# Rescheduling the hand-over from the convolution phase to the expert phase: channel sums, z transposes, routing and bias preparation

A Trainium2 kernel in raw Bass, reviewed for correctness before it was run.

## The reference

~~~python
import numpy as np
import jax
import jax.numpy as jnp
def _softmax(x, axis=-1):
    return jax.nn.softmax(x, axis=axis)
def _gelu(x):
    return jax.nn.gelu(x, approximate=True)
def _silu(x):
    return jax.nn.silu(x)
def _sigmoid(x):
    return jax.nn.sigmoid(x)
def _layernorm(x, axis=-1, eps=1e-05):
    m = jnp.mean(x, axis=axis, keepdims=True)
    v = jnp.var(x, axis=axis, keepdims=True)
    return (x - m) / jnp.sqrt(v + eps)
def _scatter_add(tgt, idx, src, axis=0):
    return tgt.at[idx].add(src)
def _segment_sum(src, seg, n):
    return jax.ops.segment_sum(src, seg, n)
kernel_name = 'mk_flamingo_gated_d1_seqx_r8_348f5e'
def setup_inputs(seed: int=0):
    np.random.seed(seed)
    _w = jnp.asarray
    def _rec_inputs():
        import jax
        import jax.numpy as jnp
        _rk = jax.random.key(seed)
        x = 0.0003765 + 1 * jax.random.normal(jax.random.fold_in(_rk, 1), (8, 128, 256), jnp.float32)
        _lenS = 128 - jax.random.randint(jax.random.fold_in(_rk, 7), (8,), 0, max(1, 128 // 4) + 1, jnp.int32)
        _lenS2 = 128 - jax.random.randint(jax.random.fold_in(_rk, 8), (8,), 0, max(1, 128 // 4) + 1, jnp.int32)
        _ctx_2048P = jax.random.normal(jax.random.fold_in(_rk, 11), (8, 16, 256), jnp.float32)
        _ctx_2048c = jax.random.dirichlet(jax.random.fold_in(_rk, 511), 0.3 * jnp.ones((16,), jnp.float32), (8, 128))
        _ctx_2048t = jnp.einsum('bsk,bkd->bsd', _ctx_2048c, _ctx_2048P)
        _ctx_2048t = _ctx_2048t * jax.lax.rsqrt(jnp.mean(jnp.square(_ctx_2048t)) + 1e-12) * 0.953939
        ctx_2048 = -0.000292821 + 1.00034 * (_ctx_2048t + 0.3 * jax.random.normal(jax.random.fold_in(_rk, 611), (8, 128, 256), jnp.float32))
        _g = jax.random.normal(jax.random.fold_in(_rk, 9001), (2, 1), jnp.float32)
        _g = jnp.sign(_g) * jnp.maximum(jnp.abs(_g), 1.0) + (_g == 0) * 1.0
        g_xattn = _g[0]
        g_ffn = _g[1]
        return (x, ctx_2048, g_xattn, g_ffn)
    x, ctx_2048, g_xattn, g_ffn = _rec_inputs()
    def _L0_xattn_setup():
        import jax, jax.numpy as jnp
        import numpy as np
        key = jax.random.key(seed)
        k1, k2, k3, k4, k5 = jax.random.split(key, 5)
        B, D_MODEL, L = (2, 128, 256)
        HEAD_DIM = 8
        H = D_MODEL // HEAD_DIM
        return {'k': jax.random.normal(k1, (B, D_MODEL, L), dtype=jnp.float32), 'v': jax.random.normal(k2, (B, D_MODEL, L), dtype=jnp.float32), 'q': jax.random.normal(k3, (B, D_MODEL, L), dtype=jnp.float32), 'ssm_kernel': jax.random.normal(k4, (H, L), dtype=jnp.float32), 'D': jax.random.normal(k5, (H,), dtype=jnp.float32), 'head_dim': HEAD_DIM}
    _L0_xattn_all = _L0_xattn_setup()
    _L0_xattn_in = {k: v for k, v in _L0_xattn_all.items() if k in ('ssm_kernel', 'D')}
    del _L0_xattn_all
    def _L0_ffn_setup():
        import jax, jax.numpy as jnp
        import numpy as np
        B, S, H, E, D, K = (2, 256, 256, 8, 256, 2)
        key = jax.random.key(seed)
        ks = jax.random.split(key, 4)
        return {'x': jax.random.normal(ks[0], (B, S, H), jnp.float32), 'router_w': jax.random.normal(ks[1], (H, E), jnp.float32) / np.sqrt(H).astype(np.float32), 'router_b': jnp.zeros((E,), jnp.float32), 'expert_w': jax.random.normal(ks[2], (E, H, D), jnp.float32) / np.sqrt(H).astype(np.float32), 'expert_b': jnp.zeros((E, D), jnp.float32), 'out_w': jax.random.normal(ks[3], (D, D), jnp.float32) / np.sqrt(D).astype(np.float32), 'out_b': jnp.zeros((D,), jnp.float32)}
    _L0_ffn_all = _L0_ffn_setup()
    _L0_ffn_in = {k: v for k, v in _L0_ffn_all.items() if k in ('router_w', 'router_b', 'expert_w', 'expert_b', 'out_w', 'out_b')}
    del _L0_ffn_all
    return {'x': x, 'ctx_2048': ctx_2048, 'g_xattn': g_xattn, 'g_ffn': g_ffn, 'L0_xattn_ssm_kernel': _L0_xattn_in['ssm_kernel'], 'L0_xattn_D': _L0_xattn_in['D'], 'L0_ffn_router_w': _L0_ffn_in['router_w'], 'L0_ffn_router_b': _L0_ffn_in['router_b'], 'L0_ffn_expert_w': _L0_ffn_in['expert_w'], 'L0_ffn_expert_b': _L0_ffn_in['expert_b'], 'L0_ffn_out_w': _L0_ffn_in['out_w'], 'L0_ffn_out_b': _L0_ffn_in['out_b']}
def reference(x, ctx_2048, g_xattn, g_ffn, L0_xattn_ssm_kernel, L0_xattn_D, L0_ffn_router_w, L0_ffn_router_b, L0_ffn_expert_w, L0_ffn_expert_b, L0_ffn_out_w, L0_ffn_out_b):
    import jax
    import jax.numpy as jnp
    def _L0_xattn_ref(k, v, q, ssm_kernel, D, head_dim):
        import jax, jax.numpy as jnp
        import numpy as np
        B, HD, L = k.shape
        H = HD // head_dim
        fft_size = 2 * L
        k_ = k.reshape(B, H, head_dim, L)
        v_ = v.reshape(B, H, head_dim, L)
        q_ = q.reshape(B, H, head_dim, L)
        kv = jnp.einsum('bhil,bhjl->bijhl', k_, v_)
        kv_f = jnp.fft.rfft(kv, n=fft_size)
        kernel_f = jnp.fft.rfft(ssm_kernel, n=fft_size)
        y = jnp.fft.irfft(kv_f * kernel_f, n=fft_size)[..., :L]
        out = y + kv * D[None, None, None, :, None]
        out = jnp.einsum('bijhl,bhil->bjhl', out, q_)
        out = jnp.transpose(out, (0, 2, 1, 3)).reshape(B, H * head_dim, L)
        return out.astype(k.dtype)
    def _L0_ffn_ref(x, router_w, router_b, expert_w, expert_b, out_w, out_b):
        import jax, jax.numpy as jnp
        import numpy as np
        B, S, H, E, D, K = (2, 256, 256, 8, 256, 2)
        num_experts = expert_w.shape[0]
        router_logits = jnp.einsum('bsh,he->bse', x, router_w) + router_b
        router_probs = jax.nn.softmax(router_logits, axis=-1)
        top_k_probs, top_k_indices = jax.lax.top_k(router_probs, K)
        top_k_probs = top_k_probs / jnp.sum(top_k_probs, axis=-1, keepdims=True)
        onehot = jax.nn.one_hot(top_k_indices, num_experts, dtype=x.dtype)
        gates = jnp.einsum('bsk,bske->bse', top_k_probs, onehot)
        expert_out = jax.nn.gelu(jnp.einsum('bsh,ehd->ebsd', x, expert_w) + expert_b[:, None, None, :])
        combined = jnp.einsum('bse,ebsd->bsd', gates, expert_out)
        return jnp.einsum('bsd,df->bsf', combined, out_w) + out_b
    x = x + jnp.tanh(g_xattn[0]) * _L0_xattn_ref(ctx_2048, ctx_2048, _layernorm(x, axis=-1), L0_xattn_ssm_kernel, L0_xattn_D, 8)
    x = x + jnp.tanh(g_ffn[0]) * _L0_ffn_ref(_layernorm(x, axis=-1), L0_ffn_router_w, L0_ffn_router_b, L0_ffn_expert_w, L0_ffn_expert_b, L0_ffn_out_w, L0_ffn_out_b)
    return x
_drawn_inputs = setup_inputs
def setup_inputs(seed=0):
    import zlib
    import numpy as np
    out = dict(_drawn_inputs(seed))
    spreads = {'L0_ffn_router_b': (0.0, 0.8), 'L0_ffn_expert_b': (0.0, 0.8), 'L0_ffn_out_b': (0.0, 2.0)}
    factors = {'L0_ffn_router_w': 4.349, 'L0_ffn_expert_w': 3.868, 'L0_ffn_out_w': 3.245}
    for name, (base, spread) in spreads.items():
        noise = np.random.default_rng([zlib.crc32(name.encode()), seed]).standard_normal(out[name].shape)
        drawn = base * np.exp(spread * noise) if base else spread * noise
        out[name] = jnp.asarray(drawn.astype(out[name].dtype))
    for name, factor in factors.items():
        out[name] = (out[name] * factor).astype(out[name].dtype)
    return out
~~~

## The kernel before

This version passed the check below.

Parts that the change does not touch are left out, as marked.

~~~python
from contextlib import ExitStack
import concourse.bass as bass
from concourse import mybir
F32 = mybir.dt.float32
F32R = mybir.dt.float32r
U32 = mybir.dt.uint32
ALU = mybir.AluOpType
ACT = mybir.ActivationFunctionType
P = 128
HD = 8
HB = HD // 2
EPS = 1e-5
RING = 4
SLOTS = 6
RAW = 4
LOADS = 4
TOEP = ((0, 1), (1, 3), (4, 4), (8, 4), (12, 4))
BY_VECTOR = (0, 4, 7, 10, 13, 16, 19, 22, 25, 28)
FOLDED = (0, 4)
WARM_UP = (12, 1, 6, 1, 5, 5)
SUMS = (18, 20, 22, 24)
ZTS = (31, 31, 31, 31)
ROUTER_SPLIT = 21
X_SCALES, X1_SCALES = 12, 31
ROUTER_REL = 15
WREL = (13, 17, 21)
EARLY = 3
RAW_SPLITS = (0, 1, 3, 7, 8)
LATE_SUMS = (3, 4, 5, 6)
LATE_ZTS = (11, 11, 12, 12)
LATE_ROUTE = 13
PROJECTION_SPLIT = 6
MIXED = (13, 15, 19, 21, 23, 25, 29)
PROJECTED = 5
def flamingo_kernel(nc, x, ctx_in, g_xattn, g_ffn, ssm_kernel, ssm_d, router_w, router_b, expert_w, expert_b,
                    out_w, out_b, out):
    B, S, L = x.shape
    H = ssm_kernel.shape[0]
    E = expert_w.shape[0]
    C = L // P
    G = 2
    BG = B // G
    CB = C * BG
    ND = HB * HD
    NP = ND + HB
    HX = HD + HB - 1
    BL = B // LOADS
    EP = E // 2
    assert S == P and H * HD == P and L == C * P and C == 2 and E * 4 * L * 4 <= 16 * 2048
    with ExitStack() as stack:
        def sb(name, shape, dt=F32):
            return stack.enter_context(nc.sbuf_tensor(name, shape, dt))
        def sem(name):
            return stack.enter_context(nc.semaphore(name))
        x_t = sb("x_t", [P, B * L])
        ctx_t = sb("ctx_t", [P, B * L])
        q_t = sb("q_t", [P, B * L])
        ctxT_t = sb("ctxT_t", [P, G * H * HX * CB])
        qT_t = sb("qT_t", [P, G * H * HX * CB])
        kv_t = sb("kv_t", [P, SLOTS * CB * NP])
        toep_t = sb("toep_t", [P, H * L])
        zq_t = sb("zq_t", [P, G * CB * HD * P])
        w_hi_t = sb("w_hi_t", [P, C * E * L], F32R)
        w_lo_t = sb("w_lo_t", [P, C * E * L], F32R)
        zT_hi_t = sb("zT_hi_t", [P, B * C * P], F32R)
        zT_lo_t = sb("zT_lo_t", [P, B * C * P], F32R)
        wlast_t = sb("wlast_t", [P, E * L])
        mix_t = sb("mix_t", [P, BG * L])
        mixT_hi_t = sb("mixT_hi_t", [P, 2 * C * P], F32R)
        mixT_lo_t = sb("mixT_lo_t", [P, 2 * C * P], F32R)
        ow_hi_t = sb("ow_hi_t", [P, C * L], F32R)
        ow_lo_t = sb("ow_lo_t", [P, C * L], F32R)
        ow_t = sb("ow_t", [P, C * L])
        obias = sb("obias", [P, L])
        rw_t = sb("rw_t", [P, C * E])
        rwlast = sb("rwlast", [P, E])
        rw_hi = sb("rw_hi", [P, C * E], F32R)
        rw_lo = sb("rw_lo", [P, C * E], F32R)
        ident = sb("ident", [P, P])
        dcol = sb("dcol", [H, 1])
        gains = sb("gains", [P, 2])
        tgains = sb("tgains", [P, 2])
        halfg = sb("halfg", [P, 2])
        neghalf = sb("neghalf", [P, BG])
        stats = sb("stats", [P, BG * 6])
        mv = sb("mv", [P, BG * 2])
        negmean = sb("negmean", [P, 2 * B])
        sumsq = sb("sumsq", [P, 2 * B])
        vareps = sb("vareps", [P, 2 * B])
        rstd = sb("rstd", [P, 2 * B])
        shift = sb("shift", [P, 2 * B])
        qscale = sb("qscale", [P, B])
        junk = sb("junk", [P, 2 * L])
        topi = sb("topi", [P, BG * 8], U32)
        top = sb("top", [P, BG * 8])
        gap = sb("gap", [P, BG])
        tgap = sb("tgap", [P, BG])
        gate2 = sb("gate2", [P, 2 * BG])
        eids = sb("eids", [P, E])
        lesser_t = sb("lesser_t", [P, BG * E])
        gates_t = sb("gates_t", [P, B * E])
        scratch = nc.dram_tensor("kpad_dram", [H, L + P], F32, kind="Internal").ap()
# ... lines 103 to 132 left out
        ring = [stack.enter_context(nc.psum_tensor(f"ring{i}", [P, 512], F32)) for i in range(RING)]
        red = [stack.enter_context(nc.psum_tensor(f"red{i}", [P, 512], F32)) for i in range(2)]
        zbank = stack.enter_context(nc.psum_tensor("zbank", [P, 512], F32))
        obank = stack.enter_context(nc.psum_tensor("obank", [P, 512], F32))
# ... lines 137 to 222 left out
        BLOCKS = [(b, k) for k in range(EP) for b in range(BG)] + [(b, k) for b in range(BG, B) for k in range(EP)]
# ... lines 224 to 311 left out
        def _(pool):
# ... lines 313 to 351 left out
            for n in range(2 * H):
# ... lines 353 to 366 left out
                for i in due(WREL, n - 4):
                    weights_low(i)
                if n == ZTS[0] - 1:
                    pool.wait_ge(queries_transposed, LOADS)
                    pool.memset(qv[:, :, L - 1:L], 1.0).then_inc(ones_ready, 1)
# ... lines 372 to 393 left out
        def _(act):
# ... lines 395 to 420 left out
                               accum_out=sumsq[:, n:n + 1]).then_inc(squares_ready, 1)
            def queries(i):
                act.wait_ge(shifts_ready, 1)
                for b in range(BL * i, BL * (i + 1)):
                    act.activation(backwards(q_t, B * L, b * L), xn[:, b, :].rearrange("p (c n) -> p c n", c=C),
                                   ACT.Identity, scale=qscale[:, b:b + 1],
                                   bias=shift[:, b:b + 1]).then_inc(late_queries_ready, 1)
            def split_weights(e):
                act.wait_ge(weights_relative, e + 1)
                act.activation(w_hi[:, :, e, :], raw[:, e % RAW], ACT.Copy).then_inc(weights_high_ready, 1)
            def projection_high():
                act.wait_ge(out_weights_in, 16)
                act.activation(ow_hi_t[:, :], ow_t[:, :], ACT.Copy).then_inc(out_weights_high_ready, 1)
            def normalise(b):
                if b % BG == 0:
                    act.wait_ge(shifts_ready, 2 + b // BG)
                    act.wait_ge(ones_ready, 1)
                act.activation(qv[:, b, 0:L - 1], xv[:, b, 0:L - 1], ACT.Identity, scale=rstd[:, B + b:B + b + 1],
                               bias=shift[:, B + b:B + b + 1]).then_inc(z_ready, 1)
            def z_high(b):
                act.wait_ge(zT_ready, b + 1)
                act.activation(zT_hi[:, b].rearrange("p c n -> p (c n)"), zbanks[b % 2][:, 0:L],
                               ACT.Copy).then_inc(z_high_ready, 1)
            def route(g):
                act.wait_ge(logits_ready, g + 1)
                act.activation(lgT_sb[:, :], red[0][0:E, :], ACT.Copy).then_inc(logits_evacuated, 1)
            def half_gains():
                act.wait_ge(tanh_ready, 1)
                act.activation(halfg[:, 0:1], tgains[:, 1:2], ACT.Copy, scale=0.5).then_inc(half_gains_ready, 1)
                act.activation(halfg[:, 1:2], tgains[:, 1:2], ACT.Copy, scale=-0.5).then_inc(half_gains_ready, 1)
            def scale_bias():
                act.wait_ge(out_bias_in, 16)
                act.activation(obias[:, :], obias[:, :], ACT.Identity, scale=tgains[:, 1:2]).then_inc(bias_scaled, 1)
            def route_gates(g):
                act.wait_ge(gap_ready, g + 1)
                act.activation(tgap[:, :], gap[:, :], ACT.Tanh, scale=0.5).then_inc(gap_tanh_ready, 1)
                act.wait_ge(gap_tanh_ready, g + 1)
                act.wait_ge(half_gains_ready, 2)
                if g:
                    act.wait_ge(gates_ready, g)
                for k in range(2):
                    act.activation(gate2[:, BG * k:BG * (k + 1)], tgap[:, :], ACT.Identity, scale=halfg[:, k:k + 1],
                                   bias=halfg[:, 0:1]).then_inc(gate_pair_ready, 1)
            def activate(n):
                for e, m in ((0, 1), (1, 1)) if n == len(BLOCKS) - 1 else ((0, 2),):
                    act.wait_ge(experts_ready, n + e + 1)
                    y = ring[(n + e) % RING][:, 0:L * m]
                    act.activation(y, y, ACT.Gelu_apprx_tanh).then_inc(gelu_ready, 1)
            def mixed(b):
                act.wait_ge(mixture_transposed, b + 1)
                if b >= 2:
                    act.wait_ge(projected, b - 1)
                act.activation(mixT_hi[:, b % 2], obank[:, 0:C * P], ACT.Copy).then_inc(mixture_high_ready, 1)
            for c in range(C):
                evacuate(ctxT, red, context_transposed, 0, c, context_evacuated)
            act.wait_ge(gains_in, 32)
            act.activation(tgains[:, :], gains[:, :], ACT.Tanh).then_inc(tanh_ready, 1)
            half_gains()
            for c in range(C):
                evacuate(ctxT, red, context_transposed, 1, c, context_evacuated)
            evacuate(qT, (zbank, obank), queries_transposed, 0, 0, act_queries_evacuated)
            for b in range(BG, B):
                statistics(b)
            for i in range(2, LOADS):
                queries(i)
            split_weights(0)
            for c in range(C):
                evacuate(qT, (zbank, obank), queries_transposed, 1, c, act_queries_evacuated)
            split_weights(1)
            split_weights(2)
            statistics(B)
            statistics(B + 1)
            statistics(B + 2)
            statistics(B + 3)
            normalise(0)
            normalise(1)
            for b in range(BG):
                z_high(b)
                if b + 2 < BG:
                    normalise(b + 2)
            route(0)
            scale_bias()
            projection_high()
            for j, (b, k) in enumerate(BLOCKS):
                activate(j)
                for i in due(LATE_SUMS, j - 1):
                    statistics(B + BG + i)
                for i in due(RAW_SPLITS, j):
                    split_weights(len(WREL) + i)
                if j == 1:
                    route_gates(0)
                if j == LATE_ZTS[0] - 2:
                    normalise(BG)
                    normalise(BG + 1)
                if j == LATE_ZTS[0] - 1:
                    normalise(BG + 2)
                    normalise(BG + 3)
                for i in due(LATE_ZTS, j):
                    z_high(BG + i)
                if j == LATE_ROUTE:
                    route(1)
                if j == LATE_ROUTE + 2:
                    route_gates(1)
                for i in due(MIXED, j):
                    mixed(i)
            act.wait_ge(mixture_transposed, B)
            act.activation(last_mixT[:, 0:P], obank[:, 0:P], ACT.Copy).then_inc(mixture_high_ready, 1)
        @block.tensor
        def _(pe):
            pe.wait_ge(identity_ready, 1)
            def warm_up(n, bank):
                for _ in range(n):
                    pe.transpose(bank[:, 0:P], ident[:, :], ident[:, :])
            def transposed(src, banks, produced, i):
                for c in range(C):
                    for b in range(BL * i, BL * (i + 1)):
                        last = pe.transpose(banks[c][:, :].rearrange("p (n b) -> p n b", b=BG)[:, :, b % BG],
                                            src[:, b, P * c:P * (c + 1)], ident[:, :])
                last.then_inc(produced, 1)
            def context(i):
                pe.wait_ge(context_in[i], 16)
                if i >= 2:
                    pe.wait_ge(context_evacuated, 4)
                transposed(cv, red, context_transposed, i)
            def queries(i):
                if i < 2:
                    pe.wait_ge(first_queries_ready, BL * (i + 1))
                else:
                    pe.wait_ge(late_queries_ready, BL * (i - 1))
                if i >= 2:
                    pe.wait_ge(act_queries_evacuated, 2)
                    pe.wait_ge(dve_queries_evacuated, 2)
                transposed(qv, (zbank, obank), queries_transposed, i)
            def ring_free(n):
                last = n - RING
                if last >= 2 * H:
                    pe.wait_ge(mixed_in, 2 * (last - 2 * H + 1))
                elif last >= 0:
                    pe.wait_ge(read_out, last + 1)
            def convolve(n):
                g, h = divmod(n, H)
                for i, (first, _) in enumerate(TOEP):
                    if n == first:
                        pe.wait_ge(toeplitz_in[i], 16)
                if by_vector(n):
                    pe.wait_ge(dve_products_ready, BY_VECTOR.index(n) + 1)
                else:
                    pe.wait_ge(pool_products_ready, n + 1 - sum(by_vector(m) for m in range(n)))
                ring_free(n)
                y = ring[n % RING][:, 0:NP * CB].rearrange("p (n a) -> p n a", a=CB)
                src = kv[:, n % SLOTS]
                first, second = slice(0, BG), slice(BG, CB)
                within, past = toep[:, h, P:2 * P], toep[:, h, 0:P]
                pe.matmul(y[:, :, first], within, src[:, :, first], start=True, stop=True)
                pe.matmul(y[:, :, second], past, src[:, :, first], start=True, stop=False)
                pe.matmul(y[:, :, second], within, src[:, :, second], start=False, stop=True).then_inc(convolved, 1)
            def sum_channels(b):
                g = b // BG
                if b % BG == 0:
                    pe.wait_ge(read_out, (g + 1) * H)
                if b >= 2:
                    pe.wait_ge(x1_ready, b - 1)
                if b == BG:
                    pe.wait_ge(logits_evacuated, 1)
                if b == BG + 1:
                    pe.wait_ge(indices_ready, 1)
                if g:
                    pe.wait_ge(dve_folded, 2)
                    pe.wait_ge(pool_folded, 2)
                slots = [i for i in range(HD) if not HB <= i < HB + FOLDED[g]]
                for c in range(C):
                    for i in slots:
                        last = pe.matmul(red[b % 2][:, P * c:P * (c + 1)], zq[:, g, i, :, BG * c + b % BG], ident[:, :],
                                         is_transpose=True, start=(i == 0), stop=(i == slots[-1]))
                last.then_inc(summed, 1)
            def z_transposed(b):
                pe.wait_ge(z_ready, b + 1)
                if b >= 2:
# ... lines 599 to 603 left out
                last.then_inc(zT_ready, 1)
            def route_logits(g):
                pe.wait_ge(router_split_ready, 2)
                pe.wait_ge(z_low_ready, BG * (g + 1))
                pe.wait_ge(x1_ready, BG * (g + 1))
                own = slice(BG * g, BG * (g + 1))
                for c in range(C):
                    for n, (w, z) in enumerate(((rw_hi, zT_hi), (rw_hi, zT_lo), (rw_lo, zT_hi))):
                        last = pe.matmul(red[0][0:E, :], w[:, E * c:E * (c + 1)], z[:, own, c, :],
                                         start=(c == 0 and n == 0), stop=(c == C - 1 and n == 2))
                last.then_inc(logits_ready, 1)
            def route_rows(g):
                pe.wait_ge(logits_evacuated, g + 1)
                for b in range(BG):
                    last = pe.transpose(red[1][:, E * b:E * (b + 1)], lgT_sb[:, P * b:P * (b + 1)], ident[0:E, 0:E])
                last.then_inc(logit_rows_ready, 1)
            def experts(n, b, k):
                ring_free(2 * H + n)
                h = ring[n % RING]
                if b == 0:
                    pe.wait_ge(weights_low_ready, 2 * k + 2)
                for e, m in ((0, 1), (1, 1)) if n == len(BLOCKS) - 1 else ((0, 2),):
                    if e:
                        h = ring[(n + 1) % RING]
                        pe.wait_ge(mixed_in, 2 * (n + 2 - RING))
                    y = h[:, 0:L * m]
                    for c in range(C):
                        hi, lo = zT_hi[:, b, c, :], zT_lo[:, b, c, :]
                        whi = w_hi[:, c, 2 * k + e:2 * k + e + m, :].rearrange("p e n -> p (e n)")
                        wlo = w_lo[:, c, 2 * k + e:2 * k + e + m, :].rearrange("p e n -> p (e n)")
                        pe.matmul(y, hi, whi, start=(c == 0), stop=False)
                        pe.matmul(y, hi, wlo, start=False, stop=False)
                        last = pe.matmul(y, lo, whi, start=False, stop=(c == C - 1))
                    last.then_inc(experts_ready, 1)
            def mix_transposed(b):
                pe.wait_ge(mixed_in, added(b, EP - 1))
                if b:
                    pe.wait_ge(mixture_low_ready, b)
                else:
                    pe.wait_ge(act_queries_evacuated, LOADS - 1)
                for c in range(C):
                    last = pe.transpose(obank[:, P * c:P * (c + 1)], mix[:, b % BG, P * c:P * (c + 1)], ident[:, :])
                last.then_inc(mixture_transposed, 1)
            def last_mixture():
                pe.wait_ge(mixture_low_ready, B - 1)
                for c in range(C):
                    pe.wait_ge(mixed_in, 2 * len(BLOCKS) + c)
                    pe.transpose((obank, red[1])[c][:, 0:P], mix[:, (B - 1) % BG, P * c:P * (c + 1)],
                                 ident[:, :]).then_inc(mixture_transposed, 1)
                pe.wait_ge(y_ready, B - 1)
                pe.wait_ge(mixture_high_ready, B)
                pe.matmul(zbank[:, 0:L], last_mixT[:, 0:P], ow[:, 0, :], start=True, stop=False)
                pe.wait_ge(mixture_low_ready, B)
                pe.matmul(zbank[:, 0:L], last_mixT[:, P:2 * P], ow[:, 1, :], start=False,
                          stop=True).then_inc(projected, 1)
            def project(b):
                if b == 0:
                    pe.wait_ge(out_weights_low_ready, 1)
                    pe.wait_ge(gates_ready, 2)
                if b:
                    pe.wait_ge(y_ready, b)
                pe.wait_ge(mixture_low_ready, b + 1)
                for c in range(C):
                    hi, lo = mixT_hi[:, b % 2, P * c:P * (c + 1)], mixT_lo[:, b % 2, P * c:P * (c + 1)]
                    pe.matmul(zbank[:, 0:L], hi, ow_hi[:, c, :], start=(c == 0), stop=False)
                    pe.matmul(zbank[:, 0:L], hi, ow_lo[:, c, :], start=False, stop=False)
                    last = pe.matmul(zbank[:, 0:L], lo, ow_hi[:, c, :], start=False, stop=(c == C - 1))
                last.then_inc(projected, 1)
            warm_up(WARM_UP[0], ring[RING - 1])
            for i in range(LOADS):
                context(i)
                warm_up(WARM_UP[i + 1], ring[RING - 1])
            for n in range(2 * H):
                convolve(n)
                if n == 0:
                    queries(0)
                    queries(1)
                if n == 14:
                    queries(2)
                if n == 15:
                    queries(3)
                for i in due(SUMS, n):
                    sum_channels(i)
                for i in due(ZTS, n):
                    z_transposed(i)
            route_logits(0)
            for j, (b, k) in enumerate(BLOCKS):
                experts(j, b, k)
                for i in due(LATE_SUMS, j):
                    sum_channels(BG + i)
                for i in due(LATE_ZTS, j):
                    z_transposed(BG + i)
                if j == 0:
                    route_rows(0)
                if j == LATE_ROUTE:
                    route_logits(1)
                if j == LATE_ROUTE + 1:
                    route_rows(1)
                for i in due(MIXED, j - PROJECTED):
                    project(i)
                for i in due(MIXED, j):
                    mix_transposed(i)
            project(B - 2)
            warm_up(WARM_UP[-1], red[0])
            last_mixture()
        @block.vector
        def _(dve):
            def statistics(b):
                dve.bn_stats(stats[:, 6 * b:6 * (b + 1)], xn[:, b, :]).then_inc(row_stats_ready, 1)
                dve.wait_ge(row_stats_ready, b + 1)
                dve.bn_aggr(mvv[:, b, :], stats[:, 6 * b:6 * (b + 1)]).then_inc(moments_ready, 1)
            def query_scales():
                dve.wait_ge(inverse_std_ready, 1)
                dve.wait_ge(tanh_ready, 1)
                dve.tensor_scalar(qscale[:, 0:BG], rstd[:, 0:BG], tgains[:, 0:1], None,
                                  ALU.mult).then_inc(first_query_scales_ready, 1)
            def evacuate_queries():
                dve.wait_ge(queries_transposed, 2)
                src = obank[:, :].rearrange("p (h i b) -> p h i b", h=H, i=HD)
                own = qT[:, 0, :, :, BG:CB]
                dve.tensor_copy(own[:, :, 0:HD], src).then_inc(dve_queries_evacuated, 1)
                dve.tensor_copy(own[:, :, HD:HX], src[:, :, 0:HX - HD]).then_inc(dve_queries_evacuated, 1)
            def queries(i):
                dve.wait_ge(first_query_scales_ready, 1)
                for b in range(BL * i, BL * (i + 1)):
                    dve.tensor_scalar(backwards(q_t, B * L, b * L), xn[:, b, :].rearrange("p (c n) -> p c n", c=C),
                                      mvv[:, b, 0:1], qscale[:, b:b + 1], ALU.subtract,
                                      ALU.mult).then_inc(first_queries_ready, 1)
            def query_products(n):
                g, h = divmod(n, H)
                if h == 0:
                    dve.wait_ge(act_queries_evacuated, 4 * g + 2)
                    dve.wait_ge(dve_queries_evacuated, 2)
                dve.wait_ge(convolved, n + 1)
                y = ring[n % RING][:, 0:NP * CB]
                pairs = y[:, 0:ND * CB].rearrange("p (d i a) -> p d i a", d=HB, i=HD)
                far = y[:, ND * CB:NP * CB].rearrange("p (i a) -> p i a", i=HB)
                q = qT[:, g, h]
                def terms(first, outer, inner, count):
                    at = (g * HD * P + h + first) * CB
                    return bass.AP(zq_t, at, [[G * CB * HD * P, P], *outer, [inner * CB, count], [1, CB]])
                dve.tensor_tensor(terms(HB * P, [[P * CB, HB]], H, HD), pairs,
                                  windows(qT_t, g, h).rearrange("p d (i a) -> p d i a", i=HD), ALU.mult)
                dve.tensor_tensor(terms(H, [[(P + H) * CB, HB - 1]], H, HD), pairs[:, 1:HB],
                                  q[:, 0:HD].unsqueeze(1).to_broadcast([P, HB - 1, HD, CB]), ALU.mult)
                dve.tensor_tensor(terms(0, [], P + H, HB), far, q[:, HB:HD], ALU.mult)
                dve.tensor_tensor(terms((HB - 1) * P + HB * H, [], H, HB), far, q[:, 0:HB],
                                  ALU.mult).then_inc(read_out, 1)
            def residual(b):
                dve.wait_ge(summed, b + 1)
                dve.wait_ge(x_rows_in[b], 16)
                row = xv[:, b, :].rearrange("p (c n) -> p c n", c=C)
                dve.tensor_tensor(row, backwards(red[b % 2], 512, 0), row, ALU.add).then_inc(x1_ready, 1)
            def z_low(b):
                dve.wait_ge(z_high_ready, b + 1)
                dve.tensor_tensor(zT_lo[:, b].rearrange("p c n -> p (c n)"), zbanks[b % 2][:, 0:L],
                                  zT_hi[:, b].rearrange("p c n -> p (c n)").bitcast(F32),
                                  ALU.subtract).then_inc(z_low_ready, 1)
            def projection_low():
                dve.wait_ge(out_weights_high_ready, 1)
                dve.tensor_tensor(ow_lo_t[:, :], ow_t[:, :], ow_hi_t[:, :].bitcast(F32),
                                  ALU.subtract).then_inc(out_weights_low_ready, 1)
            def mix_low(b):
                dve.wait_ge(mixture_high_ready, b + 1)
                dve.tensor_tensor(mixT_lo[:, b % 2], obank[:, 0:C * P], mixT_hi[:, b % 2].bitcast(F32),
                                  ALU.subtract).then_inc(mixture_low_ready, 1)
            def router_split():
                dve.wait_ge(router_relative, 1)
                dve.tensor_copy(rw_hi[:, :], rw_t[:, :]).then_inc(router_split_ready, 1)
                dve.wait_ge(router_split_ready, 1)
                dve.tensor_tensor(rw_lo[:, :], rw_t[:, :], rw_hi[:, :].bitcast(F32),
                                  ALU.subtract).then_inc(router_split_ready, 1)
            def choose(g):
                dve.wait_ge(logit_rows_ready, g + 1)
                for b in range(BG):
                    dve.max(topv[:, b, :], lgv[:, b, :]).then_inc(tops_ready, 1)
                dve.wait_ge(tops_ready, BG * (g + 1))
                dve.tensor_copy(tops, topv).then_inc(tops_copied, 1)
                dve.wait_ge(tops_copied, g + 1)
                if g:
                    dve.wait_ge(gap_tanh_ready, g)
                dve.tensor_tensor(gap[:, :], topv[:, :, 0], tops[:, :, 1], ALU.subtract).then_inc(gap_ready, 1)
                for b in range(BG):
                    last = dve.max_index(topiv[:, b, :], tops[:, b, :], lgv[:, b, :])
                last.then_inc(indices_ready, 1)
                dve.wait_ge(indices_ready, 3 * g + 1)
                dve.tensor_copy(topfv.rearrange("p k b -> p b k"), topiv[:, :, 0:2]).then_inc(indices_ready, 1)
                dve.wait_ge(indices_ready, 3 * g + 2)
                dve.tensor_tensor(hitv, eids[:, :].unsqueeze(1).unsqueeze(1).to_broadcast([P, 2, BG, E]),
                                  topfv.unsqueeze(3).to_broadcast([P, 2, BG, E]),
                                  ALU.is_equal).then_inc(indices_ready, 1)
            def weigh(g):
                dve.wait_ge(gate_pair_ready, 2 * g + 2)
                dve.wait_ge(indices_ready, 3 * g + 3)
                for k, weighed in enumerate((hitv[:, 0], lesser)):
                    dve.tensor_tensor(weighed, hitv[:, k],
                                      gate2[:, BG * k:BG * (k + 1)].unsqueeze(2).to_broadcast([P, BG, E]),
                                      ALU.mult).then_inc(hits_ready, 1)
                dve.wait_ge(hits_ready, 2 * g + 2)
                dve.tensor_tensor(gates[:, BG * g:BG * (g + 1), :], hitv[:, 0], lesser,
                                  ALU.add).then_inc(gates_ready, 1)
            def accumulate(n, b, k):
                dve.wait_ge(gelu_ready, n + 1)
                if k == 0 and b % BG == 0:
                    dve.wait_ge(gates_ready, b // BG + 1)
                if k == 0 and b >= BG:
                    dve.wait_ge(mixture_transposed, b - BG + 1)
                acc = mix[:, b % BG, :]
                for e in range(2):
                    gate = gates[:, b, 2 * k + e:2 * k + e + 1]
                    if n == len(BLOCKS) - 1 and e == 1:
                        dve.wait_ge(gelu_ready, n + 2)
                        dve.wait_ge(mixed_in, 2 * n + 1)
                        for c in range(C):
                            half = acc[:, P * c:P * (c + 1)]
                            dve.scalar_tensor_tensor(out=half, in0=ring[(n + 1) % RING][:, P * c:P * (c + 1)],
                                                     scalar=gate, in1=half, op0=ALU.mult, op1=ALU.add).then_inc(mixed_in, 1)
                    elif k == 0 and e == 0:
                        dve.tensor_scalar(acc, ring[n % RING][:, 0:L], gate, None, ALU.mult).then_inc(mixed_in, 1)
                    else:
                        dve.wait_ge(mixed_in, 2 * n + 1 if e else added(b, k - 1))
                        dve.scalar_tensor_tensor(out=acc, in0=ring[n % RING][:, L * e:L * (e + 1)], scalar=gate,
                                                 in1=acc, op0=ALU.mult, op1=ALU.add).then_inc(mixed_in, 1)
            def finish(b):
                dve.wait_ge(projected, b + 1)
                dve.wait_ge(bias_added, b + 1)
                dve.tensor_tensor(xv[:, b, :], zbank[:, 0:L], xv[:, b, :], ALU.add).then_inc(y_ready, 1)
            dve.wait_ge(taps_in, 32)
            dve.tensor_copy(kpad[:, 0:L - 1], bass.AP(mix_t, L - 1, [[BG * L, H], [-1, L - 1]]))
            dve.tensor_tensor(kpad[:, L - 1:L], taps[:, 0:1], dcol[:, :], ALU.add).then_inc(taps_reversed, 1)
            for b in range(BG):
                if b % BL == 0:
                    dve.wait_ge(x_in[b // BL], 16)
                statistics(b)
            dve.wait_ge(moments_ready, BG)
            dve.tensor_scalar(vareps[:, 0:BG], mvv[:, :, 1], EPS, None, ALU.add).then_inc(first_variances_ready, 1)
            products(dve, 0, dve_products_ready)
            query_scales()
            queries(0)
            queries(1)
            evacuate_queries()
            for n in range(2 * H):
                if by_vector(n + 3):
                    products(dve, n + 3, dve_products_ready)
                query_products(n)
                if n == ROUTER_SPLIT:
                    router_split()
                for i in due(SUMS, n - 1):
                    residual(i)
                for i in due(ZTS, n):
                    z_low(i)
            fold(dve, 1, 0, dve_folded)
            choose(0)
            weigh(0)
            fold(dve, 1, 1, dve_folded)
            for j, (b, k) in enumerate(BLOCKS):
                if j == PROJECTION_SPLIT:
                    projection_low()
                for i in due(LATE_SUMS, j - 1):
                    residual(BG + i)
                for i in due(LATE_ZTS, j):
                    z_low(BG + i)
                accumulate(j, b, k)
                if j == LATE_ROUTE + 1:
                    choose(1)
                if j == LATE_ROUTE + 2:
                    weigh(1)
                for i in due(MIXED, j - PROJECTED):
                    finish(i)
                for i in due(MIXED, j):
                    mix_low(i)
            finish(B - 2)
            dve.wait_ge(mixture_transposed, B + 1)
            dve.tensor_copy(last_mixT[:, P:2 * P], red[1][:, 0:P]).then_inc(mixture_low_ready, 1)
            finish(B - 1)
_INS = ["x", "ctx_2048", "g_xattn", "g_ffn", "L0_xattn_ssm_kernel", "L0_xattn_D", "L0_ffn_router_w", "L0_ffn_router_b",
        "L0_ffn_expert_w", "L0_ffn_expert_b", "L0_ffn_out_w", "L0_ffn_out_b"]
def kernel(**inputs):
    import numpy as _np
    import concourse.bacc as _bacc
    from concourse import mybir as _mybir
    from concourse.bass_utils import run_bass_kernel_spmd as _run
    nc = _bacc.Bacc("TRN2", target_bir_lowering=False, num_devices=1)
    arrays, args = {}, []
    for name in _INS:
        a = _np.ascontiguousarray(inputs[name])
        arrays[f"in_{name}"] = a
        args.append(nc.dram_tensor(f"in_{name}", a.shape, _mybir.dt.from_np(a.dtype), kind="ExternalInput").ap())
    shape = inputs["x"].shape
    args.append(nc.dram_tensor("out_0", shape, _mybir.dt.float32, kind="ExternalOutput").ap())
    flamingo_kernel(nc, *args)
    r = _run(nc, [arrays], core_ids=[0])
    return r.results[0]["out_0"]
~~~

## The change

The change shortens the gap between the last convolutions and the first expert matmuls. The four channel sums move to consecutive steps. The first two z transposes are spread over convolutions 30 and 31, and the other two run behind the first expert block. Routing of the first group, the bias scaling and the high half of the output weights move into the expert loop, so that expert block 0 can start on TensorE before all four rows are transposed and routed.

~~~diff
--- before.py
+++ after.py
@@ -17,10 +17,10 @@
 TOEP = ((0, 1), (1, 3), (4, 4), (8, 4), (12, 4))
 BY_VECTOR = (0, 4, 7, 10, 13, 16, 19, 22, 25, 28)
 FOLDED = (0, 4)
 WARM_UP = (12, 1, 6, 1, 5, 5)
-SUMS = (18, 20, 22, 24)
-ZTS = (31, 31, 31, 31)
+SUMS = (18, 19, 20, 21)
+ZTS = (30, 31)
 ROUTER_SPLIT = 21
 X_SCALES, X1_SCALES = 12, 31
 ROUTER_REL = 15
 WREL = (13, 17, 21)
@@ -497,19 +497,21 @@
             for b in range(BG):
                 z_high(b)
                 if b + 2 < BG:
                     normalise(b + 2)
-            route(0)
-            scale_bias()
-            projection_high()
             for j, (b, k) in enumerate(BLOCKS):
                 activate(j)
                 for i in due(LATE_SUMS, j - 1):
                     statistics(B + BG + i)
                 for i in due(RAW_SPLITS, j):
                     split_weights(len(WREL) + i)
+                if j == 0:
+                    route(0)
                 if j == 1:
                     route_gates(0)
+                if j == 2:
+                    scale_bias()
+                    projection_high()
                 if j == LATE_ZTS[0] - 2:
                     normalise(BG)
                     normalise(BG + 1)
                 if j == LATE_ZTS[0] - 1:
@@ -685,16 +687,19 @@
                 for i in due(SUMS, n):
                     sum_channels(i)
                 for i in due(ZTS, n):
                     z_transposed(i)
-            route_logits(0)
             for j, (b, k) in enumerate(BLOCKS):
                 experts(j, b, k)
                 for i in due(LATE_SUMS, j):
                     sum_channels(BG + i)
                 for i in due(LATE_ZTS, j):
                     z_transposed(BG + i)
                 if j == 0:
+                    for i in range(2, BG):
+                        z_transposed(i)
+                    route_logits(0)
+                if j == 1:
                     route_rows(0)
                 if j == LATE_ROUTE:
                     route_logits(1)
                 if j == LATE_ROUTE + 1:
@@ -851,8 +856,10 @@
                 for i in due(SUMS, n - 1):
                     residual(i)
                 for i in due(ZTS, n):
                     z_low(i)
+            z_low(2)
+            z_low(3)
             fold(dve, 1, 0, dve_folded)
             choose(0)
             weigh(0)
             fold(dve, 1, 1, dve_folded)
~~~

## The check

The check is the build for the chip, then a run in the instruction-level simulator with its race detector on. The run must end, and the outputs must be finite and agree with the reference within bounds. The ways it can end:

A. it passes
B. a data race: two accesses to the same memory (SBUF, PSUM or DRAM) that nothing orders, a PSUM bank conflict among them
C. a semaphore race: a wait that different increments can meet, or an increment or clear that is not ordered with a wait and can change what the wait sees
D. deadlock or hang: instructions wait on each other for ever, whether the build finds the cycle, the simulator stops, or the run times out
E. NaN or inf turns up in an output or on the way
F. wrong values: finite, but they differ from the reference by more than the check allows
G. a read of memory that was never written or still holds another tile's data, or an access out of bounds
H. the build refuses the kernel: no space, an operand or instruction that the hardware rules do not allow, or a check of the builder such as low-precision accumulation
I. the chip stops the program with an error

## The review, before the run

**Least trusted place: operands of `experts(0, 0, 0)`.** It reads `zT_hi[:, 0, c, :]` and `zT_lo[:, 0, c, :]`. ScalarE writes the first in `z_high(0)`, and VectorE writes the second in `z_low(0)`.

The waits inside `experts` that the call `experts(0, 0, 0)` meets are `ring_free(2 * H + n)` and, for `b == 0`, `pe.wait_ge(weights_low_ready, 2 * k + 2)`. Neither `z_high_ready` nor `z_low_ready` appears there.

Before the change, `route_logits(0)` stood ahead of the block loop. Its `pe.wait_ge(z_low_ready, BG * (g + 1))` made TensorE wait for 4, which covered every row of the group. Now `route_logits(0)` runs after `experts(0)`, inside `if j == 0:`.

Other waits that might still order the pair:
- `ring_free(32)` has last = 28, so it waits `read_out` >= 29. That is `query_products(28)` on VectorE. `z_low(0)` comes only after `query_products(30)`.
- `weights_low_ready` >= 2 comes from the Pool steps n = 17 and 21, long before.
- `z_transposed(1)` waits `z_ready` >= 2, which is `normalise(1)`. ScalarE runs that before `z_high(0)`.
- `z_transposed(2)` has the `b >= 2` guard, presumably on `z_low_ready`, but it now follows `experts(0)`.
- `convolve(31)` waits for its products and `read_out` >= 28. Neither helps.

So nothing orders either write before TensorE's read. By rough timing the values may well be there. `convolve(31)` and `z_transposed(1)` fill about a microsecond, in which a 256-column ScalarE copy and a VectorE subtract can finish. That would give right numbers in the run, but a race detector that goes by semaphores still sees an unordered write and read. If the timing were worse, the matmul would read never-written bytes.

Blocks 1 to 3 follow `route_logits(0)` in TensorE order, so they are covered. The late group is covered by `route_logits(1)` at j = 13, ahead of n = 16.

**Channel sums, SUMS = 18..21: safe.** `sum_channels(2)` waits `x1_ready` >= 1, from `residual(0)` at VectorE n = 19. `sum_channels(3)` needs 2, from n = 20. Both need only convolutions TensorE has already issued. The `red` banks alternate and are held by `x1_ready`.

**z transposes, ZTS = (30, 31): no cycle in the visible code.** `z_low(0)` waits for `z_high(0)`, which waits `zT_ready` 1 from after `convolve(30)`. `query_products(31)` needs `convolve(31)`, which waits for its products and `read_out` 28. `z_high(2)` waits `zT_ready` 3, given after `experts(0)`, and `experts(0)` does not wait on ScalarE's later work. All four `z_low` calls still happen once each, so `z_low_ready` reaches 4.

**Ones column: safe.** The Pool memset moves to n = 29. All query transposes end at n = 15, and `normalise` waits `ones_ready`.

**Routing: safe.** `route_logits(0)` writes `red[0]` after `x1_ready` >= 4. `route_rows(0)` at j = 1 waits `logits_evacuated`, given by `route(0)` after `activate(0)`. `experts(4)` waits `mixed_in` >= 2, and the routing chain for that needs only blocks 0 and 1.

**Bias and projection at j = 2: mostly safe.** `projection_low` and `finish` wait on their own semaphores. One doubt remains. `split_weights(4)` at j = 1 now precedes `scale_bias()`. If the hidden Pool tail waits for `bias_scaled` before producing the fifth relative weight, the two would lock. The race at block 0 comes earlier in any case.

**Shapes, layouts and numerics** are unchanged.

Chances: A 4%, B 84%, C 1%, D 5%, E 2%, F 1%, G 2%, H 1%, I 0%.

Forecast: B

## The result

The version failed with a data race.

~~~text
RaceCondition: Single-core race (core 0)
READ(zT_hi_t) without proper synchronization with prior op WRITE(zT_hi_t) which is Activation instruction #49, but this READ is only synchronized with Activation instructions through #48.
Prior Instruction I-394 : ACT Activation wait:S[zT_ready]>=1 out=[dt.float32r@zT_hi_t_set:[[2048, 128], [1, 256]]] in=[dt.float32@zbank_set:[[512, 128], [1, 256]], 0, 1, 0] func=ActivationFunctionType.Copy  update:S[z_high_ready]++1
Current Instruction I-865 :  PE Matmult wait:S[weights_low_ready]>=2 out=[dt.float32@ring0_set:[[512, 128], [1, 512]]] in=[dt.float32r@w_hi_t_set:[[4096, 128], [1, 512]], dt.float32r@zT_hi_t_set:[[2048, 128], [1, 128]]] start_tensor_calc=True stop_tensor_calc=False tile_size=(128, 128) tile_position=(0, 0) 
~~~

## The repair

A later version passed the same check. Against the failing version:

~~~diff
--- before.py
+++ after.py
@@ -618,18 +618,20 @@
                 pe.wait_ge(logits_evacuated, g + 1)
                 for b in range(BG):
                     last = pe.transpose(red[1][:, E * b:E * (b + 1)], lgT_sb[:, P * b:P * (b + 1)], ident[0:E, 0:E])
                 last.then_inc(logit_rows_ready, 1)
             def experts(n, b, k):
                 ring_free(2 * H + n)
                 h = ring[n % RING]
                 if b == 0:
                     pe.wait_ge(weights_low_ready, 2 * k + 2)
+                if n < BG:
+                    pe.wait_ge(z_low_ready, b + 1)
                 for e, m in ((0, 1), (1, 1)) if n == len(BLOCKS) - 1 else ((0, 2),):
                     if e:
                         h = ring[(n + 1) % RING]
                         pe.wait_ge(mixed_in, 2 * (n + 2 - RING))
                     y = h[:, 0:L * m]
                     for c in range(C):
                         hi, lo = zT_hi[:, b, c, :], zT_lo[:, b, c, :]
                         whi = w_hi[:, c, 2 * k + e:2 * k + e + m, :].rearrange("p e n -> p (e n)")
                         wlo = w_lo[:, c, 2 * k + e:2 * k + e + m, :].rearrange("p e n -> p (e n)")
~~~

## Why

The fault is a wait that left the path in front of its consumer. `experts(0, 0, 0)` on TensorE reads `zT_hi[:, 0, c, :]` and `zT_lo[:, 0, c, :]`. ScalarE writes the first in `z_high(0)`, and VectorE writes the second in `z_low(0)`.

Before the change, `route_logits(0)` stood ahead of the block loop. Its `pe.wait_ge(z_low_ready, BG * (g + 1))` made TensorE wait for 4. Each `z_low(b)` waits `z_high_ready` at b + 1 before it increments `z_low_ready`, so that one wait covered both halves of all four rows. `experts` had no z wait of its own and relied on it.

The change moves `route_logits(0)` into `if j == 0:`, which TensorE reaches after `experts(j, b, k)` with j = 0. Block 0 then runs with these waits, among others, ahead of it:
- `ring_free(32)`: last = 28, so `read_out` >= 29. This is VectorE up to `query_products(28)`, two trips before `z_low(0)`.
- `weights_low_ready` >= 2, the wait printed on the matmul in the message.
- In `z_transposed(1)`, `pe.wait_ge(z_ready, b + 1)` with b = 1, so 2. This is ScalarE up to `normalise(1)`.

ScalarE runs `normalise(0)`, `normalise(1)`, then `z_high(0)`. The message fits: the write is Activation #49, which waits `zT_ready` >= 1 and so is `z_high(0)`. The read is ordered only through #48, and the activation directly ahead in code is `normalise(1)`. The reader writes `ring0` with `start_tensor_calc=True` from `w_hi_t` and `zT_hi_t`, the first matmul of block 0.

The repair adds `if n < BG:` and `pe.wait_ge(z_low_ready, b + 1)` in `experts`. For n = 0 to 3, `BLOCKS` gives k = 0 and b = 0 to 3. Block 0 now waits for 1, that is `z_low(0)`, which itself followed `z_high(0)`. TensorE is therefore ordered behind both writes. This is a real semaphore order, so it cures the fault rather than silencing the check.

The trip n = 0 is the one that needs the wait. Blocks 1 to 3 already follow `route_logits(0)` and its wait for 4. A form limited to n = 0 should suffice (not run).

The new wait closes no cycle. `z_low(0)` needs `z_high(0)`, which needs `zT_ready` 1 from `z_transposed(0)`. TensorE issues that after `convolve(30)`, ahead of block 0.

The repaired version passed with every other moved line unchanged, among them `SUMS`, `ZTS`, the ScalarE moves of `route(0)`, `scale_bias()` and `projection_high()`, and the later `z_low(2)` and `z_low(3)`. None of those lines needed repair.

The evidence does not settle whether the values would have been right without the detector. The message names only the first conflict, on `zT_hi_t`. The same gap on `zT_lo_t`, read by the third matmul of each c, follows from the code but is not printed.

## On a chip

Harm is possible: the Trainium skill's page "Trainium Architecture — The Big Picture" says the engines run in parallel, synchronise only through semaphores, and that unsynchronised access to the same memory is a real hazard. If `z_high(0)` or `z_low(0)` ran late, block 0 would multiply whatever bytes stood in `zT_hi_t` or `zT_lo_t` and could give wrong values for row 0, at positions whose gate for expert 0 or 1 is not zero. Whether the timing on a chip would ever let that happen is not run.

## The review in hindsight

The review forecast B and named the tensors, the reader and both writers that matter. The deciding step was listing what `experts` itself waits for and noting that "Neither `z_high_ready` nor `z_low_ready` appears there." It then went through other waits that might have ordered the pair, most of them with numbers. The line about `z_ready` >= 2 reaching only `normalise(1)` is exactly the boundary between #48 and #49 in the message.

Its remark that the copies may well finish in time was marked as rough timing, and no run shows it either way. Its open doubt about `split_weights(4)` now preceding `scale_bias()` rested on Pool code that is not printed and did not come true: the repaired version keeps that order and passed.

## What to carry to other kernels

When a step is moved behind another on the same engine, list every wait inside the moved step and ask which later readers relied on it without a wait of their own. For each consumer now ahead of it, work out with numbers how far each remaining wait reaches in the producer's program order; falling one instruction short is already a race. Put the wait in the consumer; a wait on the last producer covers an earlier writer too where the code shows that the last producer itself waits for that writer, so check that link.
